# A change to a kernel

A Trainium2 kernel in Tile. Each change is traced through the code before it is run; then its result is given, and at the end why.

## The inputs

From the reference program:

~~~python
kernel_name = 'mk_seq_preln_d1_jaxref_r8_f338ad'
_drawn_inputs = setup_inputs
def setup_inputs(seed: int=0):
    np.random.seed(seed)
    _w = jnp.asarray
    def _L0_attn_setup():
        import jax, jax.numpy as jnp
        import numpy as np
        B, S, E, H, D = (4, 256, 128, 16, 64)
        def _large_negative_number(dtype):
            return jnp.asarray(-0.7 * jnp.finfo(dtype).max, dtype=dtype)
        key = jax.random.key(seed)
        k1, k2, k3 = jax.random.split(key, 3)
        x = jax.random.normal(k1, (B, S, E), dtype=jnp.float32)
        qkv_w = jax.random.normal(k2, (E, H, 3 * D), dtype=jnp.float32) * (1.0 / np.sqrt(E))
        qkv_b = jnp.zeros((H, 3 * D), dtype=jnp.float32)
        out_w = jax.random.normal(k3, (H, D, E), dtype=jnp.float32) * (1.0 / np.sqrt(H * D))
        out_b = jnp.zeros((E,), dtype=jnp.float32)
        return {'x': x, 'qkv_w': qkv_w, 'qkv_b': qkv_b, 'out_w': out_w, 'out_b': out_b}
    _L0_attn_in = _L0_attn_setup()
    def _L0_ffn_setup():
        import jax, jax.numpy as jnp
        import numpy as np
        TOP_K = 2
        def _ffn(x, gw, uw, dw):
            return jax.nn.silu(x @ gw.T) * (x @ uw.T) @ dw.T
        key = jax.random.key(seed)
        ks = jax.random.split(key, 8)
        w = lambda k, shape: jax.random.normal(k, shape, jnp.float32) * 0.02
        return dict(x=jax.random.normal(ks[0], (4, 256, 128), jnp.float32), gate_w=w(ks[1], (8, 128)), expert_gate=w(ks[2], (8, 352, 128)), expert_up=w(ks[3], (8, 352, 128)), expert_down=w(ks[4], (8, 128, 352)), shared_gate=w(ks[5], (352, 128)), shared_up=w(ks[6], (352, 128)), shared_down=w(ks[7], (128, 352)))
    _L0_ffn_in = _L0_ffn_setup()
    _d = {'L0_attn_x': _L0_attn_in['x'], 'L0_attn_qkv_w': _L0_attn_in['qkv_w'], 'L0_attn_qkv_b': _L0_attn_in['qkv_b'], 'L0_attn_out_w': _L0_attn_in['out_w'], 'L0_attn_out_b': _L0_attn_in['out_b'], 'L0_ffn_gate_w': _L0_ffn_in['gate_w'], 'L0_ffn_expert_gate': _L0_ffn_in['expert_gate'], 'L0_ffn_expert_up': _L0_ffn_in['expert_up'], 'L0_ffn_expert_down': _L0_ffn_in['expert_down'], 'L0_ffn_shared_gate': _L0_ffn_in['shared_gate'], 'L0_ffn_shared_up': _L0_ffn_in['shared_up'], 'L0_ffn_shared_down': _L0_ffn_in['shared_down']}
    _x0 = _d['L0_attn_x']
    _d['L0_attn_x'] = jax.random.normal(jax.random.fold_in(jax.random.key(seed), 1), (1, 2048, 128), dtype=_x0.dtype)
    del _x0
    return _d
def setup_inputs(seed=0):
    import zlib
    import numpy as np
    out = dict(_drawn_inputs(seed))
    spreads = {'L0_attn_qkv_b': (0.0, 0.1), 'L0_attn_out_b': (0.0, 0.1)}
    factors = {'L0_ffn_gate_w': 8.0,
     'L0_ffn_expert_gate': 8.0,
     'L0_ffn_expert_up': 8.0,
     'L0_ffn_expert_down': 8.0,
     'L0_ffn_shared_gate': 5.962,
     'L0_ffn_shared_up': 5.923,
     'L0_ffn_shared_down': 5.963}
    for name, (base, spread) in spreads.items():
        noise = np.random.default_rng([zlib.crc32(name.encode()), seed]).standard_normal(out[name].shape)
        drawn = base * np.exp(spread * noise) if base else spread * noise
        out[name] = jnp.asarray(drawn.astype(out[name].dtype))
    for name, factor in factors.items():
        out[name] = (out[name] * factor).astype(out[name].dtype)
    return out
~~~

## The kernel

This version passes the check below.

~~~python
from contextlib import ExitStack
import concourse.bass as bass
import concourse.tile as tile
from concourse import mybir
from concourse._compat import with_exitstack
from concourse.bass import ts
from concourse.masks import make_identity
F32 = mybir.dt.float32
F32R = mybir.dt.float32r
BF16 = mybir.dt.bfloat16
AF = mybir.ActivationFunctionType
ALU = mybir.AluOpType
AX = mybir.AxisListType
P = 128
W = 512
F32_MAX = 3.4028234663852886e38
MASKED = -0.7 * F32_MAX
LN_EPS = 1e-5
@with_exitstack
def attention_then_moe(
    ctx: ExitStack,
    tc: tile.TileContext,
    x: bass.AP,
    qkv_w: bass.AP,
    qk_b: bass.AP,
    v_b: bass.AP,
    out_w: bass.AP,
    out_b: bass.AP,
    gate_w: bass.AP,
    w_gate: bass.AP,
    w_up: bass.AP,
    w_down: bass.AP,
    out: bass.AP,
):
    nc = tc.nc
    _, S, E = x.shape
    _, _, H, D = qkv_w.shape
    F, NX, _ = w_down.shape
    NE = NX - 1
    NT = S // P
    NP = H // 2
    NG = S // W
    NB = W // P
    SCALE = 1.0 / D**0.5
    FCH = [(f0, min(P, F - f0)) for f0 in range(0, F, P)]
    NFC = len(FCH)
    x2 = x.rearrange("b (t p) e -> p (b t) e", p=P)
    out2 = out.rearrange("b (t p) e -> p (b t) e", p=P)
    const = ctx.enter_context(tc.tile_pool(name="const", bufs=1))
    small = ctx.enter_context(tc.tile_pool(name="small", bufs=3))
    xr = const.tile([P, NT, E], F32, name="xr")
    for g in range(NG):
        nc.sync.dma_start(xr[:, ts(g, NB), :], x2[:, ts(g, NB), :])
    bqk = const.tile([P, 2, NP], F32, name="bqk")
    wo = const.tile([P, NP, E], F32, name="wo")
    gwT = const.tile([E, NE], F32, name="gwT")
    bvT = const.tile([P, NP], F32, name="bvT")
    ob = const.tile([P, E], F32, name="ob")
    nc.scalar.preload_act_table_set("natural_log_exp_and_others")
    ident = const.tile([P, P], F32, name="ident")
    make_identity(nc, ident)
    ones = const.tile([P, D], F32, name="ones")
    nc.vector.memset(ones, 1.0)
    mask = const.tile([P, W], F32, name="mask")
    nc.gpsimd.memset(mask, 0.0)
    nc.gpsimd.affine_select(
        out=mask[:, W - P :],
        in_=mask[:, W - P :],
        compare_op=ALU.is_ge,
        fill=MASKED,
        base=0,
        pattern=[[-1, P]],
        channel_multiplier=1,
    )
    enum = const.tile([P, NB, NE], F32, name="enum")
    for e in range(NE):
        nc.gpsimd.memset(enum[:, :, e : e + 1], float(e - NE))
    comb = const.tile([P, NT, NE], F32, name="comb")
    psum = ctx.enter_context(tc.tile_pool(name="psum", bufs=2, space=bass.MemoryType.PSUM))
    def bank(name):
        return psum.tile([P, W], F32, tag="m", name=name)
    def layernorm(g, tag, norm):
        stats = small.tile([P, NB, 6], F32, tag="stats", name=f"stats_{tag}{g}")
        mv = small.tile([P, NB, 2], F32, tag="mv", name=f"mv_{tag}{g}")
        for t in range(NB):
            nc.vector.bn_stats(stats[:, t, :], xr[:, NB * g + t, :])
        for t in range(NB):
            nc.vector.bn_aggr(mv[:, t, :], stats[:, t, :])
        ve = small.tile([P, NB], F32, tag="ve", name=f"ve_{tag}{g}")
        nc.vector.tensor_scalar_add(ve, mv[:, :, 1], LN_EPS)
        rstd = small.tile([P, NB], F32, tag="rstd", name=f"rstd_{tag}{g}")
        nc.scalar.activation(rstd, ve, AF.Ln)
        nc.scalar.activation(rstd, rstd, AF.Exp, scale=-0.5)
        fix = small.tile([P, NB], F32, tag="fix", name=f"fix_{tag}{g}")
        nc.vector.tensor_mul(fix, rstd, rstd)
        nc.vector.tensor_mul(fix, fix, ve)
        nc.vector.tensor_scalar(fix, fix, -0.5, 1.5, ALU.mult, ALU.add)
        nc.vector.tensor_mul(rstd, rstd, fix)
        xn = norm.tile([P, NB, E], F32, tag="aT", name=f"xn_{tag}{g}", bufs=3)
        for t in range(NB):
            nc.vector.tensor_scalar(
                xn[:, t, :],
                xr[:, NB * g + t, :],
                mv[:, t, 0:1],
                rstd[:, t : t + 1],
                ALU.subtract,
                ALU.mult,
            )
        return xn
    def transposed(g, xn, tag):
        pt = bank(f"pt_{tag}{g}")
        for t in range(NB):
            nc.tensor.transpose(pt[:, ts(t, P)], xn[:, t, :], ident)
        return pt
    def route(g, zT):
        def t8(tag):
            return small.tile([P, NB, NE], F32, tag=tag, name=f"{tag}_{g}")
        def t1(tag):
            return small.tile([P, NB], F32, tag=tag, name=f"{tag}_{g}")
        def wide(t):
            return t.unsqueeze(2).to_broadcast([P, NB, NE])
        pr = bank(f"pr_{g}")
        for t in range(NB):
            nc.tensor.matmul(
                pr[:, ts(t, NE)], zT[:, ts(NB * g + t, P)], gwT, start=True, stop=True
            )
        lg = t8("lg")
        nc.vector.tensor_copy(lg.rearrange("p t e -> p (t e)"), pr[:, : NB * NE])
        def first_best(logits, k):
            best = t1(f"best{k}")
            nc.vector.tensor_reduce(best, logits, AX.X, ALU.max)
            eq = t8(f"eq{k}")
            nc.vector.tensor_tensor(eq, logits, wide(best), ALU.is_equal)
            nc.vector.tensor_mul(eq, eq, enum)
            low = t1(f"low{k}")
            nc.vector.tensor_reduce(low, eq, AX.X, ALU.min)
            hot = t8(f"hot{k}")
            nc.vector.tensor_tensor(hot, enum, wide(low), ALU.is_equal)
            return best, hot
        best, hot1 = first_best(lg, 1)
        rest = t8("rest")
        nc.vector.scalar_tensor_tensor(rest, hot1, -0.9 * F32_MAX, lg, ALU.mult, ALU.add)
        _, hot2 = first_best(rest, 2)
        nc.vector.tensor_add(hot1, hot1, hot2)
        pe = t8("pe")
        nc.vector.tensor_sub(pe, lg, wide(best))
        nc.scalar.activation(pe, pe, AF.Exp)
        tot = t1("tot")
        nc.vector.tensor_reduce(tot, pe, AX.X, ALU.add)
        nc.vector.reciprocal(tot, tot)
        nc.vector.tensor_mul(pe, pe, wide(tot))
        nc.vector.tensor_mul(pe, pe, hot1)
        top = t1("top")
        nc.vector.tensor_reduce(top, pe, AX.X, ALU.add)
        nc.vector.tensor_scalar_add(top, top, 1e-20)
        nc.vector.reciprocal(top, top)
        nc.vector.tensor_mul(comb[:, ts(g, NB), :], pe, wide(top))
    at = ExitStack()
    pool = at.enter_context(tc.tile_pool(name="attn", bufs=2))
    psp = at.enter_context(tc.tile_pool(name="psp", bufs=2, space=bass.MemoryType.PSUM))
    once = at.enter_context(tc.tile_pool(name="once", bufs=1))
    QD = 4
    raws, whls = {}, {}
    def load_w(q):
        raws[q] = pool.tile([E, 3, QD, D], F32, tag="wq", name=f"wq_{q}")
        nc.scalar.dma_start(raws[q], qkv_w[:, :, ts(q, QD), :])
    def split_w(q, engs):
        raw = raws.pop(q)
        t = pool.tile([E, 2, 3, QD, D], F32R, tag="whl", name=f"whl_{q}")
        engs[0](t[:, 0], raw)
        engs[1](t[:, 1], raw, t[:, 0].bitcast(F32))
        whls[q] = t
    load_w(0)
    nc.scalar.dma_start(bqk, qk_b)
    load_w(1)
    nc.sync.dma_start(wo, out_w.rearrange("(j two) d e -> (two d) j e", two=2))
    nc.sync.dma_start(bvT, v_b)
    nc.sync.dma_start(ob, out_b.partition_broadcast(P))
    nc.sync.dma_start(gwT, gate_w)
    xh = once.tile([E, S], F32R, name="xh")
    xl = once.tile([E, S], F32R, name="xl")
    Q = 32
    negs = []
    for r in range(2):
        neg = once.tile([P, NB, Q + 1], F32, name=f"neg{r}")
        nc.vector.memset(neg, 0.0)
        negs.append(neg)
    NK = 2 * NG - 1
    kts = []
    for r in range(NK):
        kt = once.tile([P, 4, W], F32R, name=f"kt{r}")
        for sl in (1, 3):
            nc.scalar.activation(
                kt[D : D + 1, sl, :], mask[D : D + 1, :], AF.Exp, scale=0.0
            )
        kts.append(kt)
    steps = [(j, g) for j in range(NP) for g in range(NG)]
    qts, vts = {}, {}
    made, maxed = set(), set()
    def kt_of(j, g):
        return kts[(j * NG + g) % NK]
    act = nc.scalar.activation
    up, dn = slice(0, D), slice(D, 2 * D)
    def qk_parts(s, which):
        j, g = steps[s]
        held = {}
        def low(dst, rows, hi):
            nc.vector.scalar_tensor_tensor(
                dst,
                held["pq"][rows],
                bqk[rows, which, j : j + 1],
                hi.bitcast(F32),
                ALU.add,
                ALU.subtract,
            )
        def high(dst, rows):
            act(dst, held["pq"][rows], AF.Identity, bias=bqk[rows, which, j : j + 1])
        def first():
            w = whls[2 * j // QD]
            hs = slice(2 * j % QD, 2 * j % QD + 2)
            cols = ts(g, W)
            pq = held["pq"] = bank(f"pq_{s}_{which}")
            nc.tensor.matmul(pq, w[:, 0, which, hs, :], xh[:, cols], start=True, stop=False)
            nc.tensor.matmul(pq, w[:, 0, which, hs, :], xl[:, cols], start=False, stop=False)
            nc.tensor.matmul(pq, w[:, 1, which, hs, :], xh[:, cols], start=False, stop=True)
            if which == 0:
                qts[s] = pool.tile([P, 4, W], F32R, tag="qt", name=f"qt_{s}", bufs=4)
            t = held["t"] = qts[s] if which == 0 else kt_of(j, g)
            high(t[up, 0, :], up)
            low(t[dn, 0, :] if which == 0 else t[up, 1, :], up, t[up, 0, :])
        def second():
            t = held["t"]
            high(t[dn, 2, :], dn)
            low(t[up, 2, :] if which == 0 else t[up, 3, :], dn, t[dn, 2, :])
        def third():
            t = held["t"]
            if which == 0:
                high(t[up, 1, :], up)
                high(t[up, 3, :], dn)
            else:
                high(t[dn, 0, :], up)
                high(t[up, 2, :], dn)
            made.add((s, which))
        return [(first, 571, 663), (second, 571, 663), (third, 1142, 0)]
    def v_parts(q, g):
        def half(i):
            if i == 0:
                vts[q, g] = pool.tile([P, NB, QD * D], F32, tag="vt", name=f"vt_{q}_{g}", bufs=6)
            vt, w = vts[q, g], whls[q]
            pv = bank(f"pv_{q}_{g}_{i}").rearrange("p (t c) -> p t c", t=2)
            for t in range(2):
                tok = ts(NB * g + 2 * i + t, P)
                nc.tensor.matmul(pv[:, t, :], xh[:, tok], w[:, 0, 2], start=True, stop=False)
                nc.tensor.matmul(pv[:, t, :], xh[:, tok], w[:, 1, 2], start=False, stop=False)
                nc.tensor.matmul(pv[:, t, :], xl[:, tok], w[:, 0, 2], start=False, stop=True)
            nc.scalar.copy(vt[:, 2 * i : 2 * i + 2, :], pv)
            made.add((q, g, i))
        return [(lambda i=i: half(i), 478, 0) for i in range(2)]
    mxs = {}
    def max_unit(s, b, c):
        j, g = steps[s]
        if (b, c) == (0, 0):
            mxs[s] = small.tile([P, 2, NB, NG], F32, tag="mx", name=f"mx_{s}")
        mx = mxs[s]
        last = c == g
        cw = (b + 1) * P if last else W
        for h in range(2):
            rows = slice(h * D, (h + 1) * D)
            sc = psp.tile([P, W], F32, tag="sm", name=f"sm_{s}_{b}_{c}_{h}")
            nc.tensor.matmul(
                sc[:, :cw],
                qts[s][rows, 2 * h, ts(b, P)],
                kt_of(j, c)[rows, 2 * h, :cw],
                start=True,
                stop=True,
            )
            m = mx[:, h, b, c : c + 1]
            if last:
                junk = pool.tile([P, W], BF16, tag="junk", name=f"junk_{s}_{b}_{h}")
                nc.vector.tensor_tensor_reduce(
                    out=junk[:, :cw],
                    in0=sc[:, :cw],
                    in1=mask[:, W - cw :],
                    scale=1.0,
                    scalar=-F32_MAX,
                    op0=ALU.add,
                    op1=ALU.max,
                    accum_out=m,
                )
            else:
                nc.vector.tensor_reduce(m, sc, AX.X, ALU.max)
    def max_parts(s):
        j, g = steps[s]
        def done():
            neg = negs[s % 2]
            nc.vector.tensor_reduce(
                neg[:, :, 0 : Q + 1 : Q],
                mxs.pop(s)[:, :, :, : g + 1].rearrange("p h b c -> p b h c"),
                AX.X,
                ALU.max,
                negate=True,
            )
        def turn():
            neg = negs[s % 2]
            pm = bank(f"pm_{s}")
            for b in range(NB):
                nc.tensor.transpose(pm[: Q + 1, ts(b, P)], neg[:, b, :], ident)
            for h in range(2):
                nc.scalar.copy(qts[s][D : D + 1, 2 * h + 1, :], pm[Q * h : Q * h + 1, :])
            maxed.add(s)
        return [(done, 0, 100), (turn, 956, 0)]
    accs, probs, avs = {}, {}, {}
    def order_of(g):
        return [NB * g + t for t in range(NB)] + list(range(NB * g))
    def scores(s, i):
        j, g = steps[s]
        kb = order_of(g)[i]
        q0 = max(0, kb - NB * g) * P
        kt, kc = kt_of(j, kb // NB), ts(kb % NB, P)
        qt = qts[s]
        p = pool.tile(
            [P, 2, W], F32, tag="acc" if i == 0 else "p", name=f"p_{s}_{i}", bufs=2 if i == 0 else 4
        )
        for h in range(2):
            st = psp.tile([P, W], F32, tag="st", name=f"st_{s}_{i}_{h}")
            nc.tensor.matmul(
                st[:, q0:], kt[:, 2 * h, kc], qt[:, 2 * h, q0:], start=True, stop=False
            )
            nc.tensor.matmul(
                st[:, q0:],
                kt[: D + 1, 2 * h + 1, kc],
                qt[: D + 1, 2 * h + 1, q0:],
                start=False,
                stop=True,
            )
            nc.scalar.activation(p[:, h, q0:], st[:, q0:], AF.Exp, scale=SCALE)
        if kb >= NB * g:
            d = p[:, :, q0 : q0 + P]
            nc.gpsimd.affine_select(
                out=d,
                in_=d,
                compare_op=ALU.is_ge,
                fill=0.0,
                base=0,
                pattern=[[0, 2], [1, P]],
                channel_multiplier=-1,
            )
        probs[s, i] = p
        if i == 0:
            accs[s] = p
    def times_v(s, i):
        j, g = steps[s]
        kb = order_of(g)[i]
        n = len(order_of(g))
        q0 = max(0, kb - NB * g) * P
        if i == 0:
            avs[s] = psp.tile([P, W], F32, tag="av", name=f"av_{s}")
        av, p = avs[s], probs.pop((s, i))
        vt = vts[2 * j // QD, kb // NB]
        for h in range(2):
            c0 = (2 * j % QD + h) * D
            nc.tensor.matmul(
                av[h * D : (h + 1) * D, q0:],
                vt[:, kb % NB, c0 : c0 + D],
                p[:, h, q0:],
                start=(i == 0),
                stop=(i == n - 1),
            )
        if i > 0:
            acc = accs[s]
            nc.gpsimd.tensor_add(acc[:, 0, q0:], acc[:, 0, q0:], p[:, 0, q0:])
            eng = nc.gpsimd if i % 2 and i < n - 2 else nc.vector
            eng.tensor_add(acc[:, 1, q0:], acc[:, 1, q0:], p[:, 1, q0:])
    def end_parts(s):
        j, g = steps[s]
        held = {}
        def total():
            acc = accs.pop(s)
            bc = held["bc"] = bank(f"bc_{s}")
            for h in range(2):
                nc.tensor.matmul(
                    bc[h * D : (h + 1) * D, :], ones, acc[:, h, :], start=True, stop=True
                )
            r = held["r"] = pool.tile([P, W], F32, tag="aT", name=f"r_{s}", bufs=3)
            act(r, bc, AF.Ln)
            act(r, r, AF.Exp, scale=-1.0)
        def divide():
            bc, r = held["bc"], held["r"]
            u = pool.tile([P, W], F32, tag="u", name=f"u_{s}", bufs=1)
            nc.vector.tensor_mul(u, bc, r)
            nc.vector.scalar_tensor_tensor(u, u, 2.0, r, ALU.subtract, ALU.mult)
            aT = held["aT"] = pool.tile([P, W], F32, tag="aT", name=f"aT_{s}", bufs=3)
            nc.vector.scalar_tensor_tensor(aT, avs.pop(s), -1.0, u, ALU.mult, ALU.mult)
        def project():
            aT = held["aT"]
            po = bank(f"po_{s}")
            for b in range(NB):
                nc.tensor.matmul(
                    po[:, ts(b, P)], aT[:, ts(b, P)], wo[:, j, :], start=True, stop=True
                )
            nc.vector.tensor_add(
                xr[:, ts(g, NB), :], xr[:, ts(g, NB), :], po.rearrange("p (b e) -> p b e", b=NB)
            )
        return [(total, 998, 0), (divide, 0, 1850), (project, 0, 602)]
    def tokens(g):
        xn = layernorm(g, "a", pool)
        pt = transposed(g, xn, "a")
        nc.scalar.copy(xh[:, ts(g, W)], pt)
        nc.vector.tensor_sub(xl[:, ts(g, W)], pt, xh[:, ts(g, W)].bitcast(F32))
    def bias():
        pb = bank("pb")
        for j in range(NP):
            if j % 4 == 0:
                bvw = pool.tile([P, 4, P], F32, tag="aT", name=f"bvw_{j}", bufs=3)
                nc.vector.tensor_copy(bvw, bvT[:, j : j + 4].unsqueeze(2).to_broadcast([P, 4, P]))
            nc.tensor.matmul(
                pb[:, :E], bvw[:, j % 4, :], wo[:, j, :], start=(j == 0), stop=(j == NP - 1)
            )
        nc.vector.tensor_add(ob, ob, pb[:, :E])
        for g in range(NG):
            nc.gpsimd.tensor_add(
                xr[:, ts(g, NB), :], xr[:, ts(g, NB), :], ob.unsqueeze(1).to_broadcast([P, NB, E])
            )
    def at_once(parts):
        for f, _, _ in parts:
            f()
    slots = [(s, i) for s, (j, g) in enumerate(steps) for i in range(NB * (g + 1))]
    LAG = 2
    first = {}
    for t, (s, i) in enumerate(slots):
        first.setdefault(s, t)
    LEAD = 18.0
    units = [(s, b, c) for s, (j, g) in enumerate(steps) for b in range(NB) for c in range(g + 1)]
    unit_slot, k, done_m, done_s = {}, 0, 0.0, 0.0
    unit_at = {}
    for t in range(-1, len(slots)):
        lead = 2.5 if t < 0 else min(LEAD, 8 + 0.5 * t)
        while k < len(units):
            s, b, c = units[k]
            w = (b + 1) / NB if c == steps[s][1] else 1.0
            if done_m + w > done_s + lead + 1e-6:
                break
            done_m += w
            unit_slot[units[k]] = t
            unit_at.setdefault(t, []).append(units[k])
            k += 1
        if t >= 0:
            i = slots[t][1]
            done_s += (NB - i) / NB if i < NB else 1.0
    assert k == len(units)
    work = []
    def plan(t, parts):
        work.append((t, len(work), parts))
    for s, (j, g) in enumerate(steps):
        t0 = min(unit_slot[s, 0, 0], first[s])
        tl = unit_slot[s, NB - 1, g]
        if t0 >= 0 and (j, g) not in ((0, 0), (0, 1)):
            plan(t0 - 4, [*qk_parts(s, 0), *qk_parts(s, 1)])
        if tl >= 0:
            plan(tl + 1, max_parts(s))
        if 2 * j % QD == 0 and (j, g) not in ((0, 0), (0, 1)):
            plan(first[s] - 5 if g < 2 else max(first[s] - 8, first[s - g] + 3), v_parts(2 * j // QD, g))
        plan(first[s] + NB * (g + 1) - 1 + LAG + 1, end_parts(s))
    for q in range(1, H // QD):
        t = first[NG * (q - 1) * QD // 2]
        engs = (nc.gpsimd.tensor_copy, nc.gpsimd.tensor_sub)
        plan(t + 8, [(lambda q=q: split_w(q, engs), 0, 0)])
        if q + 1 < H // QD:
            plan(t + 9, [(lambda q=q: load_w(q + 1), 0, 0)])
    for g in range(2, NG):
        plan(-99, [(lambda g=g: tokens(g), 478, 3000)])
    plan(2, [(bias, 0, 1200)])
    work.sort(key=lambda w: (w[0], w[1]))
    tokens(0)
    split_w(0, (nc.scalar.copy, nc.vector.tensor_sub))
    at_once(qk_parts(0, 0) + qk_parts(0, 1))
    for u in unit_at.get(-1, []):
        max_unit(*u)
    at_once(max_parts(0))
    at_once(v_parts(0, 0))
    tokens(1)
    at_once(qk_parts(1, 0) + qk_parts(1, 1))
    at_once(v_parts(0, 1))
    A_ROOM, V_ROOM = 1200, 1500
    queue = []
    def run_next():
        f, ca, cv = queue.pop(0)
        f()
        return ca, cv
    def ensure(ready):
        while not ready():
            if not queue:
                queue.extend(work.pop(0)[2])
            run_next()
    for t in range(len(slots) + LAG + 12):
        if t < len(slots):
            s, i = slots[t]
            ensure(lambda: s in maxed)
            scores(s, i)
        a_room, v_room = A_ROOM, V_ROOM
        for u in unit_at.get(t, []):
            ensure(lambda: (u[0], 0) in made and (u[0], 1) in made)
            max_unit(*u)
        while work and work[0][0] <= t:
            queue.extend(work.pop(0)[2])
        while queue:
            _, ca, cv = queue[0]
            if (ca > a_room or cv > v_room) and (a_room, v_room) != (A_ROOM, V_ROOM):
                break
            run_next()
            a_room, v_room = a_room - ca, v_room - cv
        if 0 <= t - LAG < len(slots):
            s, i = slots[t - LAG]
            j, g = steps[s]
            ensure(lambda: (2 * j // QD, order_of(g)[i] // NB, 1) in made)
            times_v(s, i)
    assert not work and not queue
    at.close()
    ffn = ctx.enter_context(tc.tile_pool(name="ffn", bufs=2))
    psf = ctx.enter_context(tc.tile_pool(name="psf", bufs=2, space=bass.MemoryType.PSUM))
    wst = ctx.enter_context(tc.tile_pool(name="wst", bufs=2))
    zT = ffn.tile([E, S], F32, name="zT", bufs=1)
    zh = ffn.tile([E, S], F32R, name="zh", bufs=1)
    zl = ffn.tile([E, S], F32R, name="zl", bufs=1)
    for g in range(NG):
        xn = layernorm(g, "m", ffn)
        pt = transposed(g, xn, "m")
        cols = ts(g, W)
        nc.scalar.copy(zT[:, cols], pt)
        nc.scalar.copy(zh[:, cols], pt)
        nc.vector.tensor_sub(zl[:, cols], pt, zh[:, cols].bitcast(F32))
        route(g, zT)
    def weights(e):
        raw = wst.tile([E, 2, F], F32, tag="raw", name=f"raw_{e}")
        nc.sync.dma_start(raw[:, 0, :], w_gate[:, e, :])
        nc.sync.dma_start(raw[:, 1, :], w_up[:, e, :])
        wd = wst.tile([P, NFC, E], F32, tag="wd", name=f"wd_{e}")
        for c, (f0, fn) in enumerate(FCH):
            nc.sync.dma_start(wd[:fn, c, :], w_down[f0 : f0 + fn, e, :])
        eh = wst.tile([E, 2, F], F32R, tag="eh", name=f"eh_{e}")
        el = wst.tile([E, 2, F], F32R, tag="el", name=f"el_{e}")
        nc.gpsimd.tensor_copy(eh, raw)
        nc.gpsimd.tensor_sub(el, raw, eh.bitcast(F32))
        return eh, el, wd
    def hidden(g, e, eh, el):
        h = ffn.tile([P, NFC, W], F32, tag="h", name=f"h_{g}_{e}")
        cols = ts(g, W)
        for c, (f0, fn) in enumerate(FCH):
            pgu = []
            for k in range(2):
                pk = psf.tile([P, W], F32, tag=f"pgu{k}", name=f"pgu{k}_{g}_{e}_{c}")
                wgh, wgl = eh[:, k, f0 : f0 + fn], el[:, k, f0 : f0 + fn]
                nc.tensor.matmul(pk[:fn], wgh, zh[:, cols], start=True, stop=False)
                nc.tensor.matmul(pk[:fn], wgh, zl[:, cols], start=False, stop=False)
                nc.tensor.matmul(pk[:fn], wgl, zh[:, cols], start=False, stop=True)
                pgu.append(pk)
            sg = ffn.tile([P, W], F32, tag="sg", name=f"sg_{g}_{e}_{c}", bufs=3)
            nc.scalar.activation(sg[:fn], pgu[0][:fn], AF.Silu)
            nc.vector.tensor_mul(h[:fn, c, :], sg[:fn], pgu[1][:fn])
        return h
    def down(g, e, h, wd):
        py = psf.tile([P, NB, E], F32, tag="py", name=f"py_{g}_{e}")
        for t in range(NB):
            for c, (f0, fn) in enumerate(FCH):
                nc.tensor.matmul(
                    py[:, t, :],
                    h[:fn, c, ts(t, P)],
                    wd[:fn, c, :],
                    start=(c == 0),
                    stop=(c == NFC - 1),
                )
        if e == NE:
            nc.vector.tensor_add(xr[:, ts(g, NB), :], xr[:, ts(g, NB), :], py)
        else:
            for t in range(NB):
                b = NB * g + t
                nc.vector.scalar_tensor_tensor(
                    xr[:, b, :], py[:, t, :], comb[:, b, e : e + 1], xr[:, b, :], ALU.mult, ALU.add
                )
    experts = [NE, *range(NE)]
    order = [(e, g) for e in experts for g in range(NG)]
    held = None
    ws = {experts[0]: weights(experts[0])}
    for n, (e, g) in enumerate([*order, (None, None)]):
        now = None
        if e is not None:
            if g == 0:
                k = experts.index(e)
                if k + 1 < NX:
                    ws[experts[k + 1]] = weights(experts[k + 1])
            eh, el, wd = ws[e]
            now = (g, e, hidden(g, e, eh, el), wd)
        if held is not None:
            down(*held)
            if held[1] == experts[-1]:
                hg = held[0]
                nc.sync.dma_start(out2[:, ts(hg, NB), :], xr[:, ts(hg, NB), :])
        held = now
def _laid_out(a):
    import numpy as _np
    E, H, D3 = a["L0_attn_qkv_w"].shape
    D = D3 // 3
    b = a["L0_attn_qkv_b"].reshape(H // 2, 2, 3, D)
    def with_shared(experts, shared):
        return _np.concatenate([a[experts], a[shared][None]])
    return {
        "x": a["L0_attn_x"],
        "qkv_w": a["L0_attn_qkv_w"].reshape(E, H, 3, D).transpose(0, 2, 1, 3),
        "qk_b": b[:, :, :2].transpose(1, 3, 2, 0).reshape(2 * D, 2, H // 2),
        "v_b": b[:, :, 2].transpose(1, 2, 0).reshape(2 * D, H // 2),
        "out_w": a["L0_attn_out_w"],
        "out_b": a["L0_attn_out_b"],
        "gate_w": a["L0_ffn_gate_w"].transpose(1, 0),
        "w_gate": with_shared("L0_ffn_expert_gate", "L0_ffn_shared_gate").transpose(2, 0, 1),
        "w_up": with_shared("L0_ffn_expert_up", "L0_ffn_shared_up").transpose(2, 0, 1),
        "w_down": with_shared("L0_ffn_expert_down", "L0_ffn_shared_down").transpose(2, 0, 1),
    }
_OUTS = [((1, 2048, 128), "float32")]
def kernel(**inputs):
    import numpy as _np
    import concourse.bacc as _bacc
    import concourse.tile as _tile
    from concourse import mybir as _mybir
    from concourse.bass_utils import run_bass_kernel_spmd as _run
    nc = _bacc.Bacc("TRN2", target_bir_lowering=False, num_devices=1)
    arrays, args = {}, []
    for name, a in _laid_out({k: _np.asarray(v) for k, v in inputs.items()}).items():
        a = _np.ascontiguousarray(a)
        arrays[f"in_{name}_dram"] = a
        args.append(
            nc.dram_tensor(
                f"in_{name}_dram", a.shape, _mybir.dt.from_np(a.dtype), kind="ExternalInput"
            ).ap()
        )
    for i, (shape, dtype) in enumerate(_OUTS):
        dt = _mybir.dt.from_np(_np.dtype(dtype))
        args.append(nc.dram_tensor(f"out_{i}_dram", shape, dt, kind="ExternalOutput").ap())
    with _tile.TileContext(nc) as tc:
        attention_then_moe(tc, *args)
    r = _run(nc, [arrays], core_ids=[0])
    got = tuple(r.results[0][f"out_{i}_dram"] for i in range(len(_OUTS)))
    return got[0]
~~~

## The check

Each version is built for the chip and then run in the instruction-level simulator with its race detector on. The run must end, and the outputs must be finite and agree with the reference within bounds. A version can fail by a data race, a semaphore race, a deadlock, NaN or inf, wrong values, a read of memory that it has not written, or a refusal by the build. The simulator fills memory that was never written with NaN and refuses most reads of bytes that still belong to an earlier tile. Tile gives a tile its slot at its first write; tiles of one tag take their slots in the order in which the code first writes them, while other ready work may be reordered; a deadlock over slots is found when the kernel is built.

## Change 1, to the kernel above

~~~diff
--- before.py
+++ after.py
@@ -162,14 +162,16 @@
     QD = 4
     raws, whls = {}, {}
     def load_w(q):
-        raws[q] = pool.tile([E, 3, QD, D], F32, tag="wq", name=f"wq_{q}")
+        raws[q] = pool.tile([E, 3, QD, D], F32, tag="wq", name=f"wq_{q}", bufs=1)
         nc.scalar.dma_start(raws[q], qkv_w[:, :, ts(q, QD), :])
     def split_w(q, engs):
         raw = raws.pop(q)
         t = pool.tile([E, 2, 3, QD, D], F32R, tag="whl", name=f"whl_{q}")
-        engs[0](t[:, 0], raw)
-        engs[1](t[:, 1], raw, t[:, 0].bitcast(F32))
         whls[q] = t
+        return [lambda i=i: piece(raw, t, i, engs) for i in range(3)]
+    def piece(raw, t, i, engs):
+        engs[0](t[:, 0, i], raw[:, i])
+        engs[1](t[:, 1, i], raw[:, i], t[:, 0, i].bitcast(F32))
     load_w(0)
     nc.scalar.dma_start(bqk, qk_b)
     load_w(1)
@@ -311,7 +313,7 @@
         return [(done, 0, 100), (turn, 956, 0)]
     accs, probs, avs = {}, {}, {}
     def order_of(g):
-        return [NB * g + t for t in range(NB)] + list(range(NB * g))
+        return [k for t in range(NB) for k in (NB * g + t, *range(t * g, (t + 1) * g))]
     def scores(s, i):
         j, g = steps[s]
         kb = order_of(g)[i]
@@ -319,7 +321,7 @@
         kt, kc = kt_of(j, kb // NB), ts(kb % NB, P)
         qt = qts[s]
         p = pool.tile(
-            [P, 2, W], F32, tag="acc" if i == 0 else "p", name=f"p_{s}_{i}", bufs=2 if i == 0 else 4
+            [P, 2, W], F32, tag="acc" if i == 0 else "p", name=f"p_{s}_{i}", bufs=3 if i == 0 else 5
         )
         for h in range(2):
             st = psp.tile([P, W], F32, tag="st", name=f"st_{s}_{i}_{h}")
@@ -355,7 +357,7 @@
         q0 = max(0, kb - NB * g) * P
         if i == 0:
             avs[s] = psp.tile([P, W], F32, tag="av", name=f"av_{s}")
-        av, p = avs[s], probs.pop((s, i))
+        av, p = avs[s], probs[s, i]
         vt = vts[2 * j // QD, kb // NB]
         for h in range(2):
             c0 = (2 * j % QD + h) * D
@@ -366,11 +368,21 @@
                 start=(i == 0),
                 stop=(i == n - 1),
             )
+    def add_up(s, i):
+        g = steps[s][1]
+        q0 = max(0, order_of(g)[i] - NB * g) * P
+        p = probs.pop((s, i))
         if i > 0:
             acc = accs[s]
-            nc.gpsimd.tensor_add(acc[:, 0, q0:], acc[:, 0, q0:], p[:, 0, q0:])
-            eng = nc.gpsimd if i % 2 and i < n - 2 else nc.vector
-            eng.tensor_add(acc[:, 1, q0:], acc[:, 1, q0:], p[:, 1, q0:])
+            af, pf = (x.rearrange("p h q -> p (h q)") for x in (acc, p))
+            cut = W + CUT
+            for eng, a0, a1 in (
+                (nc.gpsimd, q0, W),
+                (nc.gpsimd, W + q0, max(W + q0, cut)),
+                (nc.vector, max(W + q0, cut), 2 * W),
+            ):
+                if a0 < a1:
+                    eng.tensor_add(af[:, a0:a1], af[:, a0:a1], pf[:, a0:a1])
     def end_parts(s):
         j, g = steps[s]
         held = {}
@@ -426,9 +438,14 @@
             f()
     slots = [(s, i) for s, (j, g) in enumerate(steps) for i in range(NB * (g + 1))]
     LAG = 2
+    CUT = 128
     first = {}
     for t, (s, i) in enumerate(slots):
         first.setdefault(s, t)
+    def share(s, i):
+        g = steps[s][1]
+        d = order_of(g)[i] - NB * g
+        return (NB - d) / NB if d >= 0 else 1.0
     LEAD = 18.0
     units = [(s, b, c) for s, (j, g) in enumerate(steps) for b in range(NB) for c in range(g + 1)]
     unit_slot, k, done_m, done_s = {}, 0, 0.0, 0.0
@@ -445,9 +462,13 @@
             unit_at.setdefault(t, []).append(units[k])
             k += 1
         if t >= 0:
-            i = slots[t][1]
-            done_s += (NB - i) / NB if i < NB else 1.0
+            done_s += share(*slots[t])
     assert k == len(units)
+    pieces = {}
+    def split_part(q, i):
+        if i == 0:
+            pieces[q] = split_w(q, (nc.gpsimd.tensor_copy, nc.gpsimd.tensor_sub))
+        pieces[q][i]()
     work = []
     def plan(t, parts):
         work.append((t, len(work), parts))
@@ -460,19 +481,20 @@
             plan(tl + 1, max_parts(s))
         if 2 * j % QD == 0 and (j, g) not in ((0, 0), (0, 1)):
             plan(first[s] - 5 if g < 2 else max(first[s] - 8, first[s - g] + 3), v_parts(2 * j // QD, g))
-        plan(first[s] + NB * (g + 1) - 1 + LAG + 1, end_parts(s))
+        plan(first[s] + NB * (g + 1) - 1 + LAG + 2, end_parts(s))
     for q in range(1, H // QD):
         t = first[NG * (q - 1) * QD // 2]
-        engs = (nc.gpsimd.tensor_copy, nc.gpsimd.tensor_sub)
-        plan(t + 8, [(lambda q=q: split_w(q, engs), 0, 0)])
+        for i in range(3):
+            plan(t + 26 + 4 * i, [(lambda q=q, i=i: split_part(q, i), 0, 0)])
         if q + 1 < H // QD:
-            plan(t + 9, [(lambda q=q: load_w(q + 1), 0, 0)])
+            plan(t + 36, [(lambda q=q: load_w(q + 1), 0, 0)])
     for g in range(2, NG):
         plan(-99, [(lambda g=g: tokens(g), 478, 3000)])
     plan(2, [(bias, 0, 1200)])
     work.sort(key=lambda w: (w[0], w[1]))
     tokens(0)
-    split_w(0, (nc.scalar.copy, nc.vector.tensor_sub))
+    for f in split_w(0, (nc.scalar.copy, nc.vector.tensor_sub)):
+        f()
     at_once(qk_parts(0, 0) + qk_parts(0, 1))
     for u in unit_at.get(-1, []):
         max_unit(*u)
@@ -514,6 +536,8 @@
             j, g = steps[s]
             ensure(lambda: (2 * j // QD, order_of(g)[i] // NB, 1) in made)
             times_v(s, i)
+        if 0 <= t - LAG - 1 < len(slots):
+            add_up(*slots[t - LAG - 1])
     assert not work and not queue
     at.close()
     ffn = ctx.enter_context(tc.tile_pool(name="ffn", bufs=2))
@@ -635,7 +659,7 @@
     for i, (shape, dtype) in enumerate(_OUTS):
         dt = _mybir.dt.from_np(_np.dtype(dtype))
         args.append(nc.dram_tensor(f"out_{i}_dram", shape, dt, kind="ExternalOutput").ap())
-    with _tile.TileContext(nc) as tc:
+    with _tile.TileContext(nc, linearize=True) as tc:
         attention_then_moe(tc, *args)
     r = _run(nc, [arrays], core_ids=[0])
     got = tuple(r.results[0][f"out_{i}_dram"] for i in range(len(_OUTS)))
~~~

### Trace

1. Hunks in order.
- `load_w`: tag `wq` goes from 2 slots to 1.
- `split_w`: returns three lambdas over `piece`, each handling one of the q, k, v thirds of `raw` and `t`.
- `order_of`: diagonal blocks interleave with past blocks.
- `scores`: `acc` 2→3 slots, `p` 4→5.
- `times_v`: no longer pops `probs`; `add_up` does the sums, cut at column `W + CUT`.
- `share` replaces the inline weight.
- `split_part` is planned at t+26, +30, +34, and `load_w(q + 1)` at t+36.
- `end_parts` is one slot later.
- Startup runs the three pieces of `split_w(0)`.
- The main loop adds `add_up(*slots[t - LAG - 1])`.
- `TileContext(nc, linearize=True)`.

2. `wq` at startup. The code order is `load_w(0)`, the `bqk` DMA, `load_w(1)`, several sync DMAs, memsets and `kt` activations, then `tokens(0)`, then the pieces of `split_w(0)`. `wq_0` takes the only slot at its DMA. `wq_1` needs that slot at its first write, the DMA in `load_w(1)`. The slot is free only after the last reader of `wq_0`, which is `engs[1](t[:, 1, i], raw[:, i], ...)` with i=2, much later in the code. Can the DMA be held back? If ready work may pass it, the scheduler can place `tokens(0)` and the pieces first, and the DMA follows. That closes only while reordering is allowed.

3. The last hunk bears on this: `linearize=True`. By its name it keeps instructions in traced order; its body is not printed. In traced order the DMA for `wq_1` must come before `nc.scalar.copy(t[:, 0, 0], raw[:, 0])`. The DMA waits for a release that depends on that copy and on two more copies and three subtractions; these wait for their turn behind the DMA. Both DMA and copies are issued by ScalarE, whose queue the Trainium skill's PSUM page calls strict FIFO, so even a wait emitted at the DMA would stop the copies behind it. This is a cycle. The passing code had two slots, so `wq_1` never waited there.

4. Later loads. `load_w(2)` is planned at 36, after pieces of q=1 at 26, 30, 34. For q=2, `first[8]` = 80: pieces at 106, 110, 114 and `load_w(3)` at 116. For q=3, pieces come at 186 to 194. The queue is FIFO, so each load follows its predecessor's readers. Only the startup pair is inverted.

5. `whl`: two slots. `whl_1` is made at 26, first used near 75 by `v_parts(1, 0)`. `whl_2` is written at 106, when j=0,1 no longer need `whl_0`. Each piece writes both `t[:, 0, i]` and `t[:, 1, i]`, so all six planes are written before use.

6. `order_of`. g=0: 0,1,2,3. g=1: 4,0,5,1,6,2,7,3. g=3: 12,0,1,2,13,3,4,5,14,6,7,8,15,9,10,11. All 4(g+1) blocks appear once, and i=0 is always kb=NB*g with q0=0, so `start=(i == 0)` covers all 512 columns of each half of `av`. The last block carries only `stop`. Sums are unchanged apart from rounding.

7. `kt` ring of 7. Tile (j,3) overwrites (j-1,0), whose last score for g=3 is kb=3, now at i=5. With T the first slot of j, units of (j,3) need done_m 20.5 ≤ done_s + 18, so t0 = T+4 and `qk_parts` is planned at T, after all scores of (j-1,3). `qt` with 4 slots holds (j,0) to (j,3) at T, which fits.

8. `p` lifetime. At slot t, `scores` makes p_t while t-1, t-2, t-3 are live, since `add_up` for t-3 is at the end of the iteration. That is four of five slots, `acc` aside. `acc` lives until `total`, planned at slot t_l+4, and three slots suffice.

9. `add_up` ranges. q0=0: GpSimd takes 0..512 and 512..640, VectorE 640..1024. q0=128: GpSimd 128..512, second range 640..640 is skipped, VectorE 640..1024. q0=384: 384..512 and 896..1024. Columns below q0 are never read, so no unwritten bytes enter. All operands are in SBUF, legal for GpSimd. The last `add_up` is at t_l+3 and `total` is planned at t_l+4, so the accumulator is complete.

10. `av`, 2 slots. Around T, `qk_parts` of (j,3) fills T to T+3; `total` of (j-1,3) runs at T+4, `divide` at T+5. The third `av`, of (j,1), is first written at T+6 after the queue. It fits by one slot.

11. SBUF in bytes per partition. `attn`: 3072 + 12288 + 32768 + 24576 + 2048 + 12288 + 20480 + 6144 + 2048 = 115712. `once`: 16384 + 1056 + 57344 = 74784, plus about 32 padding. `const`: 16384. `small`: about 1440 × 3 = 4320. The total is about 211232, against about 208 KiB from the SBUF page. It fits by under 2 KiB. PSUM: `m`, `sm`, `st`, `av` at two banks each are 8 banks, unchanged.

12. Weighing. Arithmetic, coverage, space and later slot orders hold. The one cycle is `load_w(1)` on a single `wq` slot before the readers of `wq_0`, with reordering switched off by the new flag. It would be met when the build allocates slots, before any value is computed. The remaining doubt is what the unprinted flag does; if reordering survives, the startup load is merely late and the version would pass. The forecast is a slot deadlock found at build.

Verdict before the run: it deadlocks (chance of passing: 14 in 100).

### Result

The version deadlocked.

~~~text
DeadlockException: Deadlock detected!
Tile wq_1_109 (needed by I-110, InstDMACopy from kernel.py::166) is waiting for a slot of tag 'wq' of pool 'attn' (bufs=1); all of that tag's slots are held by wq_0_106.
If the tiles on a line above must be live at the same time, raise bufs= for their tag or give some of them another tag.
  line 662, in kernel: with _tile.TileContext(nc, linearize=True) as tc:
~~~

## Trying a fix

Steps 2 and 3 found it: `wq_0` holds the single slot that `wq_1`'s DMA, I-110, needs. `load_w(1)` must follow `split_w(0)`. The same inversion remains at `weights(experts[k + 1])`: its two-slot `wd` write precedes the held `down` reading expert k-1's tile; `g == 1` is late enough.

~~~diff
--- before.py
+++ after.py
@@ -175,5 +175,4 @@
     load_w(0)
     nc.scalar.dma_start(bqk, qk_b)
-    load_w(1)
     nc.sync.dma_start(wo, out_w.rearrange("(j two) d e -> (two d) j e", two=2))
     nc.sync.dma_start(bvT, v_b)
@@ -496,4 +495,5 @@
     for f in split_w(0, (nc.scalar.copy, nc.vector.tensor_sub)):
         f()
+    load_w(1)
     at_once(qk_parts(0, 0) + qk_parts(0, 1))
     for u in unit_at.get(-1, []):
@@ -609,5 +609,5 @@
         now = None
         if e is not None:
-            if g == 0:
+            if g == 1:
                 k = experts.index(e)
                 if k + 1 < NX:
~~~

All readers of `wq_0` now precede `wq_1`, which is split only from slot 26. At `g == 1` the previous expert's last `down` is already traced, and the next weights still arrive before their use. No bytes are added. The remaining risks are the SBUF margin under 2 KiB and the `av` ring, where `divide` precedes the third tile by one slot. A pass is likely. Chance of passing: 83 in 100.

The patched version passed the check.

The run confirms that the build orders the whole program and that the values agree; it was not run on a chip. The patch cures both slot cycles, though the `g == 1` hunk was not tested alone. It gives up the early `wq_1` load and one token group of lead for each next expert. The single slot, the split pieces and the flag stay. A third `wd` slot was another place to mend.

## Why change 1 failed

A slot is freed only after its tile's last use, so with one slot and a fixed traced order that use must be traced before the next tile's first write. The rule comes from the message and the code. The flag's body is not printed, so its part is likely rather than shown. Two `wq` slots protected the startup loads before the change.

A second cycle, which the message never reached, breaks the same rule with two slots: while the tile just before is still held, the reader of the tile two before must come first. Under `if g == 0:`, the iteration (`experts[1]`, 0) traces `weights(experts[2])`, a third `wd`. The reader of the first, `down(*held)` for (`experts[0]`, g=3), is traced later in that iteration. The original kernel had the same line, but without the flag it could reorder. That cycle follows from the code; no run showed it.

On a chip. The build stops while the instructions are being ordered, so no program exists and nothing reaches a chip.

The trace in hindsight. The forecast was right. Steps 2 and 3 decided it. Step 5 is false: "first used near 75 by `v_parts(1, 0)`". The units of s=8 start at slot 60 (68.25 ≤ 50.25 + 18), so `qk_parts(8, ...)`, planned at 56, uses `whl_1` first; the last piece is planned at 34, so the order still holds. Step 12 is false: "later slot orders hold" and "The one cycle". By the code, the `wd` order in the expert loop, which the trace never visited, is a second cycle; the patched version does not have it. Step 3 rested on the unprinted body of `linearize=True`; the result supports its reading. The recounted space sum, 211232 bytes, stands.

To carry over. When a change fixes the traced order, check for every pool tag that the last use of the tile giving up its slot is traced before the first write of the tile taking it. Include prefetch loops the diff leaves alone, such as `weights` before `down(*held)`.
